# A change to a kernel

A Trainium2 kernel in raw Bass. Each change is traced through the code before it is run; then its result is given, and at the end why.

## The inputs

The reference program's inputs, by name, type and shape:

~~~text
x: float32 [8, 256, 128]
ctx_1024: float32 [8, 256, 128]
mask_BxS_ik0: int32 [8, 256]
mask_Bx1x1xS2_ff0: float32 [8, 1, 1, 256]
L0_ffn_W1: float32 [512, 128]
L0_ffn_b1: float32 [512]
L0_ffn_W2: float32 [128, 512]
L0_ffn_b2: float32 [128]
L1_xattn_Wq: float32 [128, 1024]
L1_xattn_Wkv: float32 [128, 2048]
L1_xattn_Wout: float32 [1024, 128]
L1_xattn_bout: float32 [128]
L1_ffn_bn_gamma: float32 [128]
L1_ffn_bn_beta: float32 [128]
L1_ffn_w_q: float32 [2048, 128]
L1_ffn_keys_p: float32 [8, 32, 2, 128]
L1_ffn_down: float32 [8192, 128]
L1_ffn_up: float32 [8192, 128]
L2_xattn_Wq: float32 [128, 128]
L2_xattn_bq: float32 [128]
L2_xattn_Wk: float32 [128, 128]
L2_xattn_bk: float32 [128]
L2_xattn_Wv: float32 [128, 128]
L2_xattn_bv: float32 [128]
L2_xattn_Wo: float32 [128, 128]
L2_xattn_bo: float32 [128]
L2_ffn_w_red: float32 [128, 16]
L2_ffn_wg: float32 [8, 16]
L2_ffn_W1: float32 [8, 128, 256]
L2_ffn_b1: float32 [8, 256]
L2_ffn_W2: float32 [8, 256, 128]
L2_ffn_b2: float32 [8, 128]
L3_xattn_Wq: float32 [128, 1024]
L3_xattn_Wk: float32 [128, 1024]
L3_xattn_Wv: float32 [128, 1024]
L3_xattn_Wo: float32 [1024, 128]
L3_ffn_gate_w: float32 [8, 128]
L3_ffn_we_gate: float32 [8, 128, 128]
L3_ffn_we_up: float32 [8, 128, 128]
L3_ffn_we_down: float32 [8, 128, 128]
L3_ffn_ws_gate: float32 [256, 128]
L3_ffn_ws_up: float32 [256, 128]
L3_ffn_ws_down: float32 [128, 256]
~~~

## The kernel

This version passes the check below. Parts that the changes do not touch are left out, as marked.

~~~python
from contextlib import ExitStack
import concourse.bass as bass
from concourse import mybir
from concourse.alu_op_type import AluOpType as ALU
ACT = mybir.ActivationFunctionType
AX = mybir.AxisListType.X
F32 = mybir.dt.float32
BF16 = mybir.dt.bfloat16
I32 = mybir.dt.int32
U32 = mybir.dt.uint32
P = 128
D = 128
BATCH, SEQ = 8, 256
TOKENS = BATCH * SEQ
TILES = TOKENS // P
TPB = SEQ // P
HEADS = 16
PAIRS = HEADS // 2
STEPS = PAIRS // 2
BIG = 3.0e38
GROUP = 512
GROUPS = TOKENS // GROUP
TPG = GROUP // P
# ... lines 24 to 31 stand in the diff
    layer.ctx, layer.xn, layer.ln, layer.stat, layer.stages = c["ctx"], c["xn"], c["ln"], c["stat"], c["stages"]
class Wide:
    def __init__(self, kind, base, number):
        self.kind, self.wide, self.number = kind, True, number
        take_counts(self, base)
        self.pairs = number * BATCH * PAIRS
        self.batches, self.values = number * BATCH, number * BATCH * 4
        self.after = dict(base, ctx=base["ctx"] + BATCH, xn=base["xn"] + TPB * BATCH, ln=base["ln"] + BATCH,
                          stat=base["stat"] + 7 * BATCH, stages=base["stages"] + 1)
class Narrow:
    def __init__(self, kind, base, number):
        self.kind, self.wide, self.number = kind, False, number
        take_counts(self, base)
        self.after = dict(base, ctx=base["ctx"] + (BATCH if kind == "raw" else 0), xn=base["xn"] + TPB * BATCH, ln=base["ln"] + BATCH,
                          stat=base["stat"] + 7 * BATCH, stages=base["stages"] + 1)
    def g(self, b):
        return BATCH * self.number + b
    def lns(self, m):
        return BATCH * self.number + m + 1
def known_below(g, n):
    return isinstance(g, int) and g < n
def build(nc, w, out, layers):
    with ExitStack() as ctx:
        def sb(name, shape, dt=F32):
            return ctx.enter_context(nc.sbuf_tensor("sb_" + name, shape, dt))
        def sem(name):
            return ctx.enter_context(nc.semaphore(name))
        x = sb("x", [P, TILES, D])
        xn_all = sb("xn_all", [P, TILES, D])
        xnT_all = sb("xnT_all", [P, TOKENS])
        ident = sb("ident", [P, P])
        identB = sb("identB", [P, P], BF16)
        triB = sb("triB", [P, 2, P], BF16)
        onesB = sb("onesB", [P, P], BF16)
        headmask = sb("headmask", [P, HEADS])
# ... lines 67 to 75 stand in the diff
        ctxT_in = sb("ctxT_in", [P, SEQ])
        ctxT = sb("ctxT", [P, SEQ])
        xn = sb("xn", [P, TPB, D])
        xnT = sb("xnT", [P, SEQ])
        QT = sb("QT", [P, PAIRS, SEQ])
        KM = sb("KM", [P, PAIRS, 2, SEQ])
        VP = sb("VP", [P, TPB, HEADS, P])
        both = sb("both", [P, 4096])
        OT = sb("OT", [P, PAIRS, SEQ])
        flat_pt = (both[:, 0:2048], both[:, 2048:4096], KM[:].rearrange("p a b c -> p (a b c)")[:, 0:2048],
                   KM[:].rearrange("p a b c -> p (a b c)")[:, 2048:4096])
        KMS = QT[:, 0:4, :]
        KV = QT[:, 4:8, :].rearrange("p (b f) n -> p b f n", b=2)
        QA, OTN = OT[:, 0:4, :], OT[:, 4:8, :].rearrange("p a b -> p (a b)")
        flat_vp = VP[:].rearrange("p a b c -> p (a b c)")
        XA = flat_vp[:, 0:2048].rearrange("p (b i s d) -> p b i s d", b=2, i=TPB, s=4)
        VPN = flat_vp[:, 2048:4096].rearrange("p (b t s r c) -> p b t s r c", b=2, t=TPB, s=4, r=4)
# ... lines 93 to 99 left out
        QK = KM
        PRW = both[:].rearrange("p (g h i k) -> p g h i k", g=4, h=2, i=TPB)
        PTW = QT[:].rearrange("p a b -> p (a b)").rearrange("p (g h i q) -> p g h i q", g=2, h=2, i=TPB)
        VW = VP[:].rearrange("p a b c -> p (a b c)")[:, 0:2048].rearrange("p (i n) -> p i n", i=TPB)
# ... lines 104 to 107 left out
        rowmask = sb("rowmask", [P, TILES], I32)
# ... lines 109 to 116 left out
        WO3 = sb("WO3", [P, PAIRS, D])
        WQ2, WK2, WV2, WO2 = (sb(n, [P, D]) for n in ("WQ2", "WK2", "WV2", "WO2"))
        bq2, bk2 = (sb(n, [P, 1]) for n in ("bq2", "bk2"))
        bo1, bo2, bq2row = (sb(n, [P, D]) for n in ("bo1", "bo2", "bq2row"))
        bv2 = sb("bv2", [P, D])
        psum = ctx.enter_context(nc.psum_tensor("bank", [P, 8 * GROUP], F32))
        bank = [psum[:, i * GROUP:(i + 1) * GROUP] for i in range(8)]
        x_in, x_rest_in = sem("x_in"), sem("x_rest_in")
        const_in = sem("const_in")
        rowmask_in, keymask_in = sem("rowmask_in"), sem("keymask_in")
        rowpen_ready = sem("rowpen_ready")
        w_in = [sem(f"w_in{i}") for i in range(8)]
        ctx_in, nat_in, ctx_all_in = sem("ctx_in"), sem("nat_in"), sem("ctx_all_in")
        pre_done, pre_out = sem("pre_done"), sem("pre_out")
        n_half, n_copied = sem("n_half"), sem("n_copied")
        out_done = sem("out_done")
        setup_done = sem("setup_done")
# ... lines 134 to 140 stand in the diff
        n_ln, n_xnT, n_kq, n_kq_out, n_vq = sem("n_ln"), sem("n_xnT"), sem("n_kq"), sem("n_kq_out"), sem("n_vq")
        n_km, n_ka, n_xa, n_vp, n_masks = sem("n_km"), sem("n_ka"), sem("n_xa"), sem("n_vp"), sem("n_masks")
        n_s, n_max, n_t, n_qa, n_st = sem("n_s"), sem("n_max"), sem("n_t"), sem("n_qa"), sem("n_st")
        n_exp, n_av, n_ot, n_back = sem("n_exp"), sem("n_av"), sem("n_ot"), sem("n_back")
        n_inv, n_fin, n_out = sem("n_inv"), sem("n_fin"), sem("n_out")
        n_biased, n_added, n_added0 = sem("n_biased"), sem("n_added"), sem("n_added0")
        wq_ready = sem("wq_ready")
        w_scores, w_pen, w_neg, w_exp = sem("w_scores"), sem("w_pen"), sem("w_neg"), sem("w_exp")
        w_turn = sem("w_turn")
        w_inv, w_norm, w_turned = sem("w_inv"), sem("w_norm"), sem("w_turned")
        w_pt = [sem("w_pt0"), sem("w_pt1")]
        w_av, w_ot = sem("w_av"), sem("w_ot")
        w_qk, w_qk_out, w_v, w_v_out = sem("w_qk"), sem("w_qk_out"), sem("w_v"), sem("w_v_out")
        w_ln, w_ln_out, w_out, w_added = sem("w_ln"), sem("w_ln_out"), sem("w_out"), sem("w_added")
# ... lines 155 to 175 stand in the diff
        for kind in kinds[:layers]:
            if kind.startswith("ffn"):
                plan.append(FeedForward(kind, now))
            elif kind in ("rows", "keys"):
                plan.append(Wide(kind, now, ("rows", "keys").index(kind)))
# ... lines 181 to 187 stand in the diff
                A.zeros = zeros
        ctxT_v = w["ctxT"]
        ctxN_v = w["ctx"]
        ffn = feed_forward(nc, ctx, sb, sem, S, w)
        keys_all = ffn.WKQ[:].rearrange("p a b -> p (a b)")
        block = ctx.enter_context(nc.Block())
        layer_of = {k: i for i, k in enumerate(kinds)}
        weights = {"rows": (WQ1, WK1, WV1, WO1), "keys": (WQ3, WK3, WV3, WO3), "bias": (WQ2, WK2, WV2, WO2)}
        @block.sync
        def _(sp):
            sp.dma_start(x[:, 0:TPB, :], w["x"][:, 0:TPB, :]).then_inc(x_in, 16)
            sp.dma_start(ctxT_in[:], ctxT_v[:, 0:SEQ]).then_inc(ctx_in, 16)
            for dst, name in ((headmask, "headmask"), (ident, "ident"), (identB, "identB"), (triB, "triB")):
                sp.dma_start(dst[:], w[name]).then_inc(const_in, 16)
            sp.dma_start(x[:, TPB:TILES, :], w["x"][:, TPB:TILES, :]).then_inc(x_rest_in, 16)
            sp.dma_start(ctxN, ctxN_v[0]).then_inc(nat_in, 16)
            ffn.loads(sp, "ffn0")
# ... lines 205 to 214 left out
            for A in layers_attn:
                more = A is not layers_attn[-1]
                if A.kind == "keys":
                    sp.wait_ge(ffn.lnT_done, 3 * GROUPS)
                    sp.dma_start(keymask, w["keymask"].broadcast_to([P, TOKENS])).then_inc(keymask_in, 16)
                if A.kind == "bias":
                    sp.wait_ge(stage_done, A.stages - 1)
# ... lines 222 to 232 left out
                if A is layers_attn[0]:
                    for kind, pairs in layer_weights:
                        if kind.startswith("ffn"):
                            ffn.loads(sp, kind)
# ... lines 237 to 241 left out
            for kind, pairs in layer_weights:
                sp.wait_ge(w_in[layer_of[kind]], 16 * (len(pairs) or ffn.n_loads(kind)))
            sp.wait_ge(w_in[1], 16 * ffn.n_loads("ffn0"))
# ... lines 245 to 247 left out
            if plan[-1].kind == "ffn3":
                for g in range(GROUPS):
                    sp.wait_ge(ffn.added[3], g + 2)
                    tiles = slice(TPG * g, TPG * g + TPG)
                    sp.dma_start(out[:, tiles, :], x[:, tiles, :]).then_inc(out_done, 16)
                sp.wait_ge(out_done, 16 * GROUPS)
            else:
                sp.wait_ge(stage_done, len(plan))
# ... lines 256 to 267 left out
        def narrow_tensor(pe, A):
            WQ, WK, WV, WO = weights.get(A.kind, (None,) * 4)
            biased_kind = A.kind == "bias"
            def turn_norm(m):
                pe.wait_ge(xn_ready, A.xn + TPB * m + TPB)
# ... lines 273 to 336 left out
            def turn_queries(b):
# ... lines 338 to 341 left out
                for half_ in range(2):
                    for s in range(2):
                        for i in range(TPB):
                            at = s * SEQ + (0 if i == 1 else P)
                            last = pe.transpose(bank[4 + half_][:, at:at + P], XA[:, b % 2, i, 2 * half_ + s, :],
# ... lines 347 to 396 left out
            def turn_back(b, half_):
                pe.wait_ge(n_ot, 2 * A.g(b) + half_ + 1)
                pe.wait_ge(n_exp, 3 * A.g(b) + 3)
                for s in range(2):
                    for i in range(TPB):
                        at = (2 * half_ + s) * SEQ + (0 if i == 1 else P)
                        to = s * SEQ + i * P
                        last = pe.transpose(bank[6 + half_][:, to:to + P], OTN[:, at:at + P], ident[:])
# ... lines 405 to 407 left out
            if A.stages:
                pe.wait_ge(stage_done, A.stages)
            else:
                pe.wait_ge(const_in, 16 * 4)
            pe.wait_ge(zeros_done, A.zeros)
# ... lines 413 to 455 left out
        def narrow_scalar(act, A):
# ... lines 457 to 485 left out
            def copy_half(n, k):
                at = 3 * A.g(n) + k
                act.wait_ge(n_s, at + 1)
                if 3 * n + k >= 2:
                    act.wait_ge(n_max, at - 1)
                act.activation(halves[:, at % 2, :], psum[:, 2 * GROUP:4 * GROUP], ACT.Copy).then_inc(n_copied, 1)
# ... lines 492 to 511 left out
            if A.stages:
                act.wait_ge(stage_done, A.stages)
# ... lines 514 to 539 left out
        def narrow_vector(dve, A, following):
            biased_kind = A.kind == "bias"
            def normalise(m):
                dve.wait_ge(newton_step, LN_CHAIN * (A.ln + m + 1))
# ... lines 544 to 547 left out
                for i in range(TPB):
                    dve.tensor_scalar(xn[:, i, :], x[:, TPB * m + i, :], mv[:, i, 0:1], rstd[:, i:i + 1],
                                      ALU.subtract, ALU.mult).then_inc(xn_ready, 1)
# ... lines 551 to 553 left out
            def queries(m):
# ... lines 555 to 557 left out
                for i in range(TPB):
                    last = dve.tensor_tensor(own_queries(m, i),
                                             bank[2][:, SEQ + i * P:SEQ + (i + 1) * P].rearrange(
                                                 "p (r s c) -> p r s c", r=4, s=4),
                                             bq2row[:].rearrange("p (r s c) -> p r s c", r=4, s=4), ALU.add)
                last.then_inc(n_xa, 1)
            def add_out(b, where):
# ... lines 565 to 567 left out
                dve.tensor_tensor(xb, where[:, 0:SEQ].rearrange("p (i d) -> p i d", i=TPB), xb, ALU.add)\
                   .then_inc(n_added, 1)
            def maxima(n, k):
                at = 3 * A.g(n) + k
                dve.wait_ge(n_s, at + 1)
# ... lines 573 to 575 left out
                dve.wait_ge(n_copied, at + 1)
                reduce_half(n, k, 2, halves[:, at % 2, :]).then_inc(n_max, 1)
# ... lines 578 to 588 left out
            def finish(b, half_):
# ... lines 590 to 597 left out
                for s in range(2):
                    last = dve.tensor_tensor(own[:, 2 * half_ + s], src[:, s, :, :, 0:8],
                                             inv[:, s].unsqueeze(3).broadcast_to([P, TPB, 4, 8]), ALU.mult)
                last.then_inc(n_fin, 1)
            if not A.stages:
# ... lines 603 to 605 left out
                dve.tensor_reduce(slabmask[:], headmask[:].rearrange("p (r s) -> p s r", s=4), AX, ALU.add)\
                   .then_inc(n_masks, 1)
                dve.tensor_reduce(oneat[:], ident[:].rearrange("p (r c) -> p c r", c=32)[:, 0:32:16, :], AX, ALU.add)\
                   .then_inc(n_masks, 1)
                dve.wait_ge(n_masks, 2)
                dve.tensor_scalar(notat[:], oneat[:], -1.0, 1.0, ALU.mult, ALU.add).then_inc(n_masks, 1)
# ... lines 612 to 614 left out
            dve.wait_ge(zeros_done, A.zeros)
# ... lines 616 to 642 left out
            if biased_kind:
                for back in range(BATCH - 3, BATCH):
                    add_out(back, bank[2 + back % 2])
                    if back == BATCH - 2 and following:
                        dve.wait_ge(n_added, back + 1)
                        ffn.early_stats(dve, following)
                dve.wait_ge(n_added, BATCH)
            else:
                if following:
                    dve.wait_ge(n_added0, BATCH - 1)
                    ffn.early_stats(dve, following)
                dve.wait_ge(n_added0, BATCH)
            dve.nop().then_inc(stage_done, 1)
        def narrow_pool(pool, A):
            biased_kind = A.kind == "bias"
            def key_forms(m):
# ... lines 659 to 665 left out
                for s in range(4):
                    last = pool.tensor_scalar(KMS[:, s, :], src, slabmask[:, s:s + 1], zero1[:],
                                              ALU.mult, ALU.add)
# ... lines 669 to 671 left out
                for half_ in range(2):
                    at = 1 - half_
                    last = pool.tensor_scalar(KV[:, m % 2, half_, :], src, notat[:, at:at + 1], oneat[:, at:at + 1],
                                              ALU.mult, ALU.add)
                last.then_inc(n_ka, 1)
            def own_parts(m):
                pool.wait_ge(xn_ready, A.xn + TPB * m + TPB)
# ... lines 679 to 683 left out
            def own_values(m):
# ... lines 685 to 689 left out
                    pool.wait_ge(n_av, 2 * A.g(m - 2) + 2)
                for kt in range(TPB):
                    to = VPN[:, m % 2, kt, :, :, 0:8].rearrange("p s r c -> p r s c")
                    if biased_kind:
                        last = pool.tensor_tensor(to, values_all[:, TPB * m + kt, :].rearrange(
                            "p (r s c) -> p r s c", r=4, s=4),
                            bv2[:].rearrange("p (r s c) -> p r s c", r=4, s=4), ALU.add)
                    else:
                        last = pool.tensor_copy(to, ctxN[:, kt, :].rearrange("p (r s c) -> p r s c", r=4, s=4))
                last.then_inc(n_vp, 1)
            def bias_residual(m):
                pool.wait_ge(xn_ready, A.xn + TPB * m + TPB)
                xb = x[:, TPB * m:TPB * m + TPB, :]
                pool.tensor_tensor(xb, xb, bo2[:].unsqueeze(1).broadcast_to([P, TPB, D]), ALU.add).then_inc(n_biased, 1)
            def add_heads(b):
                pool.wait_ge(n_fin, 2 * A.g(b) + 2)
# ... lines 706 to 716 stand in the diff
                pool.wait_ge(w_in[layer_of[A.kind]], 16 * 9)
                key_forms(0)
                bias_residual(0)
            else:
                key_forms(0)
                own_parts(0)
            own_values(0)
# ... lines 724 to 730 stand in the diff
                        bias_residual(m)
                    key_forms(m)
                    own_values(m)
                if b >= 0 and not biased_kind:
                    add_heads(b)
        def clear(pool, A):
            pool.memset(VP[:], 0.0).then_inc(zeros_done, 1)
            pool.wait_ge(zeros_done, A.zeros - 1)
            pool.memset(VPN[:].rearrange("p b t s r c -> p (b t s r) c")[:, :, 8:9], 1.0).then_inc(zeros_done, 1)
        def wide_parts(eng, step):
            for u in range(STEPS):
                step("first", 0, u)
            with eng.Fori(1, BATCH - 1) as b:
                for u in range(STEPS):
                    step("loop", b, u)
            for u in range(STEPS):
                step("last", BATCH - 1, u)
# ... lines 748 to 751 left out
        def wide_tensor(pe, A):
# ... lines 753 to 757 left out
            def norm(b):
                pe.wait_ge(xn_ready, A.xn + TPB * b + TPB)
# ... lines 760 to 840 left out
            def step(part, b, u):
                more, behind = part != "last", part != "first"
# ... lines 843 to 868 left out
            pe.wait_ge(stage_done, A.stages)
# ... lines 870 to 875 left out
            wide_parts(pe, step)
# ... lines 877 to 882 left out
        def wide_scalar(act, A):
# ... lines 884 to 914 left out
            def step(part, b, u):
                more, behind = part != "last", part != "first"
# ... lines 917 to 930 left out
            act.wait_ge(stage_done, A.stages)
            queries_keys(0, 1)
            wide_parts(act, step)
# ... lines 934 to 938 left out
        def wide_vector(dve, A, following):
# ... lines 940 to 946 left out
            def normalise(b):
                dve.wait_ge(newton_step, LN_CHAIN * (A.ln + b + 1))
                for i in range(TPB):
                    dve.tensor_scalar(xn[:, i, :], x[:, TPB * b + i, :], mv[:, i, 0:1], rstd[:, i:i + 1],
                                      ALU.subtract, ALU.mult).then_inc(xn_ready, 1)
# ... lines 952 to 965 left out
            def add_out(b):
# ... lines 967 to 970 left out
                dve.tensor_tensor(xb, bank[7][:, 0:SEQ].rearrange("p (i d) -> p i d", i=TPB), xb, ALU.add)\
                   .then_inc(w_added, 1)
            def maxima(b, t):
# ... lines 974 to 982 left out
                for i in range(TPB):
                    mask = pen[:, i:i + 1].broadcast_to([P, SEQ]) if A.kind == "rows" else pen[:]
                    for h in range(2):
                        dve.tensor_tensor_reduce(PRW[:, t % 4, h, i, :], s[:, h, i, :], mask, -1.0, BIG, ALU.add,
# ... lines 987 to 998 left out
            def step(part, b, u):
                more, behind = part != "last", part != "first"
# ... lines 1001 to 1029 left out
            if A.kind == "rows":
                dve.wait_ge(rowmask_in, 16)
                dve.tensor_scalar(rowpen[:], rowmask[:], -1.0, PENALTY, ALU.add, ALU.mult).then_inc(rowpen_ready, 1)
# ... lines 1033 to 1037 left out
            norm_out(0)
            queries_keys(0, 0)
            values(0, 0)
            wide_parts(dve, step)
            last_b = BATCH - 1
            copy_pt(last_b, 6)
            copy_pt(last_b, 7)
            if following:
                ffn.early_stats(dve, following)
            add_out(last_b)
            dve.wait_ge(w_added, A.batches + BATCH)
            dve.nop().then_inc(stage_done, 1)
        def wide_pool(pool, A):
            def step(part, b, u):
                for t in (2 * u, 2 * u + 1):
                    pool.wait_ge(w_inv, A.pairs + PAIRS * b + t + 1)
                    for i in range(TPB):
# ... lines 1055 to 1068 stand in the diff
        @block.tensor
        def _(pe):
            for A in plan:
                if isinstance(A, Wide):
                    wide_tensor(pe, A)
                elif isinstance(A, Narrow):
                    narrow_tensor(pe, A)
                else:
                    ffn.tensor(pe, A)
        @block.scalar
        def _(act):
            for A in plan:
                if isinstance(A, Wide):
                    wide_scalar(act, A)
                elif isinstance(A, Narrow):
                    narrow_scalar(act, A)
                else:
                    ffn.scalar(act, A)
        def norm_stats(dve, A, b):
            base = A.stat + 7 * b
            for i in range(TPB):
                dve.bn_stats(stats[:, i, :], x[:, TPB * b + i, :]).then_inc(stat_step, 1)
            dve.wait_ge(stat_step, base + 2)
            own_wait(dve)
# ... lines 1093 to 1099 stand in the diff
        def start_vector(dve, A):
            if A.kind != "bias":
                take_context(dve, A, 0)
            norm_stats(dve, A, 0)
        @block.vector
        def _(dve):
            ffn.setup_vector(dve)
            for A, following in zip(plan, plan[1:] + [None]):
                if isinstance(A, Wide):
                    wide_vector(dve, A, following)
                elif isinstance(A, Narrow):
# ... lines 1111 to 1131 stand in the diff
                pool.wait_ge(w_in[layer_of[A.kind]], 16 * WIDE_LOADS[A.kind])
                pool.tensor_scalar(wq[:], wq[:], 64 ** -0.5, 1.0, ALU.mult, ALU.mult).then_inc(wq_ready, 1)
            else:
                clear(pool, A)
        @block.gpsimd
        def _(pool):
            for A, following in zip(plan, plan[1:] + [None]):
                if isinstance(A, Wide):
                    wide_pool(pool, A)
# ... lines 1141 to 1147 stand in the diff
        take_counts(self, base)
        self.index = int(kind[3:])
        norms = 3 if kind == "ffn1" else 2
        self.after = dict(base, xn=base["xn"] + TILES, ln=base["ln"] + norms,
                          stat=base["stat"] + 2 * TILES + 6 + (GROUPS + 4 if norms == 3 else 0),
                          stages=base["stages"] + 1)
EARLY = TILES - TPB
NE_USED = 1024
CHUNKS = NE_USED // P
PK_HEADS, NK, TOPK = 8, 32, 8
BANDS = ((0, 1, 8, 0), (1, 2, 4, 8), (2, 4, 2, 12), (4, 8, 1, 16))
CANDIDATES = 20
EXPERTS = 8
CAPACITY = 640
# ... lines 1162 to 1170 stand in the diff
    abssum = sb("abssum", [P, 2])
    onesF = sb("onesF", [P, P])
    half, neghalf = sb("half", [P, 2]), sb("neghalf", [P, 2])
    above, below = OT[:, 0:2, :].rearrange("p a b -> p (a b)"), OT[:, 2:4, :].rearrange("p a b -> p (a b)")
    absjunk = OT[:, 4:6, :].rearrange("p a b -> p (a b)")
    hidden = QT[:].rearrange("p a b -> p (a b)").rearrange("p (s n) -> p s n", s=4)
    WKQ, keysT = sb("WKQ", [P, 16, P]), sb("keysT", [P, 512])
    AK = QT[:, 0:2, :].rearrange("p a b -> p (a b)")
    downT, up = sb("downT", [P, NE_USED]), sb("up", [P, CHUNKS, D])
    gamma, beta = sb("gamma", [P, 1]), sb("beta", [P, 1])
    bnstats, bnmv = sb("bnstats", [P, GROUPS, 6]), sb("bnmv", [P, 2])
    bn_a, bn_c = sb("bn_a", [P, 1]), sb("bn_c", [P, 1])
    xbT = QT[:, 2, :].rearrange("p (a b) -> p a b", a=2)
    sims = OT[:].rearrange("p a b -> p (a b)").rearrange("p (g n) -> p g n", g=4)
    top = sb("top", [P, 2, 16, TOPK])
    combos = QT[:, 4, 0:PK_HEADS * CANDIDATES].rearrange("p (h n) -> p h n", h=PK_HEADS)
    best = sb("best", [P, 2, PK_HEADS, TOPK])
    pairsum = KM[:].rearrange("p a b c -> p (a b c)").rearrange("p (r n) -> p r n", r=4)
    gated = both[:].rearrange("p (r n) -> p r n", r=4)
# ... lines 1190 to 1202 left out
    before = sb("before", [P, P], BF16)
    gt = {n: sb("g_" + n, [P, TILES, EXPERTS]) for n in ("lg", "m8", "e8", "idxf", "oh1", "oh2", "comb", "t1", "pre", "r")}
    idx8 = sb("idx8", [P, TILES, EXPERTS], U32)
# ... lines 1206 to 1209 left out
    act_ring = both[:, 0:2048].rearrange("p (r n) -> p r n", r=4)
    gated_ring = both[:, 2048:4096].rearrange("p (r n) -> p r n", r=4)
    shared_u = VP[:].rearrange("p a b c -> p (a b c)")[:, 0:2048].rearrange("p (r n) -> p r n", r=4)
    first_acts = [KM[:].rearrange("p a b c -> p (a b c)")[:, n * GROUP:(n + 1) * GROUP] for n in range(8)]
    first_acts += [VP[:].rearrange("p a b c -> p (a b c)")[:, n * GROUP:(n + 1) * GROUP] for n in range(8)]
    shared_out = OT[:].rearrange("p (g a) b -> p g (a b)", g=GROUPS)
# ... lines 1216 to 1245 left out
    sh_down, sh_out, sh_added = sem("sh_down"), sem("sh_out"), sem("sh_added")
    class Programs:
        pass
    F = Programs()
    F.lnT_done, F.added, F.WKQ, F.sums = lnT_done, added, WKQ, mixed
    lists = {
        "ffn0": ((W1T, "W1T"), (W2T, "W2T"), (b1c, "b1c"), (b2c, "b2c")),
        "ffn1": ((WKQ, "WKQ"), (keysT, "keysT"), (downT, "downT"), (up, "up"), (gamma, "gamma"), (beta, "beta")),
        "ffn2": ((F1, "F1"), (F2, "F2"), (f1b, "f1b"), (b2pad, "b2pad"), (wredT, "wredT"), (wg, "wg"),
                 (sel, "sel"), (iota8, "iota8")),
        "ffn3": ((gateW[:, 1, :], "gateW3"), (WG, "WG"), (WU, "WU"), (WD, "WD"), (SG, "SG"), (SU, "SU"), (SD, "SD"),
                 (before, "before")),
    }
    layer_no = {"ffn0": 1, "ffn1": 3, "ffn2": 5, "ffn3": 7}
    def loads(sp, kind):
        for dst, name in lists[kind]:
# ... lines 1262 to 1279 stand in the diff
                dve.tensor_scalar(xn_all[:, i, :], x[:, i, :], mv[:, i, 0:1], rstd[:, i:i + 1],
                                  ALU.subtract, ALU.mult).then_inc(xn_ready, 1)
    def norm_tensor(pe, A):
        for g in range(GROUPS):
            pe.wait_ge(xn_ready, A.xn + TPG * (g + 1))
            for i in range(TPG):
                last = pe.transpose(bank[g][:, i * P:(i + 1) * P], xn_all[:, TPG * g + i, :], ident[:])
            last.then_inc(lnT_done, 1)
    def norm_scalar(act, A):
        for g in range(GROUPS):
            act.wait_ge(lnT_done, GROUPS * A.index + g + 1)
            act.activation(xnT_all[:, g * GROUP:(g + 1) * GROUP], bank[g][:], ACT.Copy).then_inc(xnT_ready, 1)
    def back_tensor(pe, A, g, home):
        pe.wait_ge(outT_ready[A.index], g + 1)
        pe.wait_ge(added[A.index], g + 1)
        for i in range(TPG):
            last = pe.transpose(home[:, i * P:(i + 1) * P], outT[:, i * P:(i + 1) * P], ident[:])
        last.then_inc(back_done[A.index], 1)
    def add_vector(dve, A, g, home):
# ... lines 1299 to 1302 left out
        dve.tensor_tensor(xg, home[:].rearrange("p (i d) -> p i d", i=TPG), xg, ALU.add).then_inc(added[A.index], 1)
    def known_zero(g):
        return isinstance(g, int) and g == 0
    def groups(eng, body):
        body(0)
        with eng.Fori(1, GROUPS) as g:
            body(g)
    def with_adds(dve, A, home, body, before_last):
# ... lines 1311 to 1313 left out
        add_vector(dve, A, GROUPS - 1, home)
    def tensor0(pe, A):
        pe.wait_ge(setup_done, 2)
# ... lines 1317 to 1320 left out
        def body(g):
            if known_zero(g):
                pe.wait_ge(xnT_ready, GROUPS * A.index + GROUPS)
# ... lines 1324 to 1339 left out
        back_tensor(pe, A, GROUPS - 1, bank[5])
# ... lines 1341 to 1357 left out
    def vector0(dve, A, before_last):
        def ternary():
            dve.wait_ge(abs_sum, 1)
            dve.tensor_scalar(half[:], bank[6][:, 0:2], 1.0 / (512 * D), 1e-8, ALU.mult, ALU.max)\
               .then_inc(scale_ready, 1)
            dve.wait_ge(scale_ready, 1)
            dve.tensor_scalar(neghalf[:], half[:], -0.5, None, ALU.mult).then_inc(scale_ready, 1)
            dve.wait_ge(scale_ready, 2)
            dve.tensor_scalar(half[:], half[:], 0.5, None, ALU.mult).then_inc(scale_ready, 1)
            dve.wait_ge(scale_ready, 3)
            for n, wt in enumerate((W1T, W2T)):
# ... lines 1369 to 1375 left out
                dve.tensor_tensor(wt[:], wt[:], below, ALU.add).then_inc(tern_step, 1)
# ... lines 1377 to 1383 left out
    def steps1(eng, step):
        far = TILES
        for t in range(TPG):
            step(t, far, t, t)
        with eng.Fori(1, GROUPS - 1) as g:
            for t in range(TPG):
                step(far, far, TPG * g + t, t)
        for t in range(TPG):
            step(far, TPG - 1 - t, TILES - TPG + t, t)
# ... lines 1393 to 1396 left out
    def tensor1(pe, A):
# ... lines 1398 to 1421 left out
        def step(first, last_, i, t):
# ... lines 1423 to 1445 left out
        pe.wait_ge(xnT_ready, GROUPS * A.index + GROUPS)
# ... lines 1447 to 1452 left out
        steps1(pe, step)
# ... lines 1454 to 1457 left out
    def scalar1(act, A):
# ... lines 1459 to 1482 left out
        def step(first, last_, i, t):
# ... lines 1484 to 1501 left out
        steps1(act, step)
    def pool1(pool, A):
        def step(first, last_, i, t):
            pool.wait_ge(sims_ready, i + 1)
            s = sims[:, t % 4, :].rearrange("p (h q k) -> p h q k", h=PK_HEADS, q=2)
            for h in range(PK_HEADS):
                if first > 0 or h >= 4:
                    pool.wait_ge(gated_ready, PK_HEADS * i + h - 3)
                dst = pairsum[:, h % 4, :].rearrange("p (i j) -> p i j", i=NK)
                pool.tensor_tensor(dst, s[:, h, 0, :].unsqueeze(2).broadcast_to([P, NK, NK]),
                                   s[:, h, 1, :].unsqueeze(1).broadcast_to([P, NK, NK]), ALU.add)\
                    .then_inc(sum_ready, 1)
        steps1(pool, step)
    def vector1(dve, A, before_last):
        norm_vector(dve, A)
        dve.wait_ge(xnT_ready, GROUPS * A.index + GROUPS)
        for g in range(GROUPS):
            dve.bn_stats(bnstats[:, g, :], xnT_all[:, g * GROUP:(g + 1) * GROUP]).then_inc(stat_step, 1)
        at = A.stat + 2 * TILES + 6
# ... lines 1521 to 1527 stand in the diff
        dve.tensor_tensor(bn_a[:], rstd[:, 0:1], gamma[:], ALU.mult).then_inc(bn_step, 1)
        dve.wait_ge(bn_step, 1)
        dve.tensor_tensor(bn_c[:], bnmv[:, 0:1], bn_a[:], ALU.mult).then_inc(bn_step, 1)
        dve.wait_ge(bn_step, 2)
        dve.tensor_tensor(bn_c[:], beta[:], bn_c[:], ALU.subtract).then_inc(bn_ready, 1)
        def tops(i, t, lo, hi):
            if lo == 0:
                dve.wait_ge(sims_ready, i + 1)
                S["own_wait"](dve)
            for n in range(lo, hi):
                dve.max(top[:, t % 2, n, :], sims[:, t % 4, n * NK:(n + 1) * NK]).then_inc(top_done, 1)
        def combine(i, t):
            dve.wait_ge(top_done, 16 * i + 16)
            pair = top[:, t % 2].rearrange("p (h q) k -> p h q k", q=2)
            for lo, hi, n, at in BANDS:
                dst = combos[:, :, at:at + (hi - lo) * n].rearrange("p h (a b) -> p h a b", b=n)
                dve.tensor_tensor(dst, pair[:, :, 0, lo:hi].unsqueeze(3).broadcast_to([P, PK_HEADS, hi - lo, n]),
                                  pair[:, :, 1, 0:n].unsqueeze(2).broadcast_to([P, PK_HEADS, hi - lo, n]), ALU.add)\
                   .then_inc(combos_done, 1)
        def bests(i, t, lo, hi):
            if lo == 0:
                dve.wait_ge(combos_done, len(BANDS) * (i + 1))
                S["own_wait"](dve, 1)
            for h in range(lo, hi):
                dve.max(best[:, t % 2, h, :], combos[:, h, :]).then_inc(best_done, 1)
        def mix(i, t):
            dve.wait_ge(wT_done, PK_HEADS * i + PK_HEADS)
            dve.wait_ge(act_ready[1], 2 * i + 2)
            for half_ in range(2):
                hg = HG[:, t % 2, 4 * half_:4 * half_ + 4, :]
                wt = bank[4 + half_][:].rearrange("p (c n) -> p c n", c=4)
                dve.tensor_tensor(hg, wt, hg, ALU.mult).then_inc(mixed, 1)
        def add_tile(i):
            dve.wait_ge(back_done[1], i + 1)
            xi = x[:, bass.ds(i, 1), :].rearrange("p a d -> p (a d)")
            dve.tensor_tensor(xi, bank[7][:, 0:D], xi, ALU.add).then_inc(added[1], 1)
        def step(first, last_, i, t):
            dve.wait_ge(best_done, PK_HEADS * i + PK_HEADS)
            for h in range(PK_HEADS):
# ... lines 1567 to 1570 left out
                dve.scalar_tensor_tensor(out=gated[:, h % 4, :], in0=pairsum[:, h % 4, :],
                                         scalar=best[:, t % 2, h, TOPK - 1:TOPK], in1=sig_bank(h),
                                         op0=ALU.is_ge, op1=ALU.mult).then_inc(gated_ready, 1)
# ... lines 1574 to 1588 left out
        steps1(dve, step)
# ... lines 1590 to 1600 left out
    def up3(pe, g, n):
        if known_zero(g) and n < 2:
            pe.wait_ge(sh_act, 2 * GROUPS - 1 + n)
# ... lines 1604 to 1635 left out
    def pool3(pool, A):
        def product(q):
# ... lines 1638 to 1640 left out
            pool.tensor_tensor(gated_ring[:, q % 4, :], shared_u[:, q % 4, :], act_ring[:, q % 4, :], ALU.mult)\
                .then_inc(sh_prod, 1)
        def add(g):
            pool.wait_ge(sh_out, g + 1)
            xg = x[:, TPG * g:TPG * g + TPG, :]
            pool.tensor_tensor(xg, xg, shared_out[:, g, :].rearrange("p (i d) -> p i d", i=TPG), ALU.add)\
                .then_inc(sh_added, 1)
        for q in range(2 * GROUPS):
            product(q)
            if q >= 5 and q % 2 == 1:
                add((q - 5) // 2)
        add(GROUPS - 2)
        add(GROUPS - 1)
    def gate_logits(pe, A):
        k = A.index - 2
        for i in range(TILES):
            if i % TPG == 0:
                pe.wait_ge(xnT_ready, GROUPS * A.index + i // TPG + 1)
# ... lines 1659 to 1686 left out
    def gate_vector(dve, A):
# ... lines 1688 to 1713 left out
        if k == 1:
            link(dve.tensor_tensor(oh2[:], wide(gt["idxf"][:, :, 1]), iota, ALU.is_equal))
            dve.tensor_tensor(picks[:], oh1[:], oh2[:], ALU.add).then_inc(count_done, 1)
        dve.wait_ge(gexp_done, k + 1)
        link(dve.tensor_reduce(gs["z"][:], e8[:], AX, ALU.add))
        link(dve.reciprocal(gs["zi"][:], gs["z"][:]))
        if k == 0:
            link(dve.tensor_tensor(comb[:], oh1[:], wide(gs["zi"][:]), ALU.mult))
        else:
            link(dve.tensor_tensor(gs["p1"][:], e8[:, :, 0], gs["zi"][:], ALU.mult))
            link(dve.tensor_tensor(gs["p2"][:], e8[:, :, 1], gs["zi"][:], ALU.mult))
            link(dve.tensor_tensor(gs["den"][:], gs["p1"][:], gs["p2"][:], ALU.add))
            link(dve.tensor_scalar(gs["den"][:], gs["den"][:], 1e-20, None, ALU.add))
            link(dve.reciprocal(gs["di"][:], gs["den"][:]))
            link(dve.tensor_tensor(gs["w1"][:], gs["p1"][:], gs["di"][:], ALU.mult))
            link(dve.tensor_tensor(gs["w2"][:], gs["p2"][:], gs["di"][:], ALU.mult))
            link(dve.tensor_tensor(oh1[:], oh1[:], wide(gs["w1"][:]), ALU.mult))
            link(dve.tensor_tensor(oh2[:], oh2[:], wide(gs["w2"][:]), ALU.mult))
            link(dve.tensor_tensor(comb[:], oh1[:], oh2[:], ALU.add))
# ... lines 1733 to 1736 left out
            link(dve.tensor_tensor(comb[:], comb[:], pre[:], ALU.mult))
# ... lines 1738 to 1755 left out
    def prepare_vector(dve):
        dve.wait_ge(w_in[5], 16 * len(lists["ffn2"]))
        dve.tensor_tensor(wsq[:], wg[:], wg[:], ALU.mult).then_inc(gate_w_step, 1)
        dve.wait_ge(gate_w_step, 1)
        dve.tensor_reduce(wnorm[:, 0:1], wsq[:], AX, ALU.add).then_inc(gate_w_step, 1)
# ... lines 1761 to 1765 left out
        dve.tensor_scalar(wgn[:], wg[:], wnorm[:, 3:4], None, ALU.mult).then_inc(gate_w_step, 2)
# ... lines 1767 to 1781 left out
    def tensor2(pe, A):
# ... lines 1783 to 1814 left out
        back_tensor(pe, A, GROUPS - 1, bank[7])
# ... lines 1816 to 1836 left out
    def vector2(dve, A, before_last):
# ... lines 1838 to 1840 left out
        def body(g):
            for n in range(16):
# ... lines 1843 to 1848 left out
                dve.tensor_tensor(gated_ring[:, n % 4, :], bank[4 + n // 2 % 2][:], acts, ALU.mult)\
# ... lines 1850 to 1853 left out
    def tensor3(pe, A):
# ... lines 1855 to 1870 left out
        pe.wait_ge(sh_out, GROUPS - 1)
# ... lines 1872 to 1875 left out
        def body(g):
            for n in range(EXPERTS):
                if known_zero(g) and n == 1:
                    pe.wait_ge(sh_out, GROUPS)
# ... lines 1880 to 1890 left out
        back_tensor(pe, A, GROUPS - 1, bank[7])
# ... lines 1892 to 1921 left out
    def vector3(dve, A, before_last):
# ... lines 1923 to 1925 left out
        def body(g):
            for n in range(EXPERTS):
# ... lines 1928 to 1934 left out
                dve.tensor_tensor(shared_u[:, n % 4, :], up_bank[:], act_ring[:, n % 4, :], ALU.mult)\
                   .then_inc(prod_step, 1)
                dve.wait_ge(prod_step, EXPERTS * g + n + 1)
                dve.wait_ge(bc_done[1], EXPERTS * g + n + 1)
                dve.tensor_tensor(gated_ring[:, n % 4, :], bank[4 + n % 2][:], shared_u[:, n % 4, :],
                                  ALU.mult).then_inc(gated_done[1], 1)
                if n == 1 and not known_zero(g):
                    add_vector(dve, A, g - 1, bank[7])
        with_adds(dve, A, bank[7], body, before_last)
    def setup_vector(dve):
        dve.memset(onesB[:], 1.0).then_inc(setup_done, 1)
        dve.memset(onesF[:], 1.0).then_inc(setup_done, 1)
    def tensor(pe, A):
        pe.wait_ge(stage_done, A.stages)
        {"ffn0": tensor0, "ffn1": tensor1, "ffn2": tensor2, "ffn3": tensor3}[A.kind](pe, A)
    def scalar(act, A):
        act.wait_ge(stage_done, A.stages)
        {"ffn0": scalar0, "ffn1": scalar1, "ffn2": scalar2, "ffn3": scalar3}[A.kind](act, A)
    def vector(dve, A, before_last):
# ... lines 1954 to 1966 stand in the diff
    F.early_stats = early_stats
    F.n_loads = lambda kind: len(lists[kind])
    F.loads, F.setup_vector, F.tensor, F.scalar, F.vector, F.pool = loads, setup_vector, tensor, scalar, vector, pool
    return F
def kernel(**inputs):
    import ml_dtypes
    import numpy as np
    import concourse.bacc as bacc
    from concourse.bass_utils import run_bass_kernel_spmd
    a, outs = lay_out(np, ml_dtypes, **{k: np.asarray(v) for k, v in inputs.items()})
    nc = bacc.Bacc("TRN2", target_bir_lowering=False, num_devices=1)
    w = {n: nc.dram_tensor("in_" + n, v.shape, mybir.dt.from_np(v.dtype), kind="ExternalInput").ap()
         for n, v in a.items()}
    out = nc.dram_tensor("out_x", outs, F32, kind="ExternalOutput").ap()
    build(nc, w, out, len(LAYERS))
    r = run_bass_kernel_spmd(nc, [{"in_" + n: v for n, v in a.items()}], core_ids=[0])
    y = r.results[0]["out_x"]
    return y.transpose(1, 0, 2).reshape(BATCH, SEQ, D)
def lay_out(np, ml_dtypes, **i):
# ... lines 1986 to 1990 left out
    sel = np.zeros((P, EXPERTS, P), np.float32)
    for e in range(EXPERTS):
        sel[[e, 32 + e, 64 + e], e, :] = 1.0
    b2pad = np.zeros((P, D), np.float32)
# ... lines 1995 to 2022 left out
        before=(np.arange(P)[:, None] < np.arange(P)[None, :]).astype(bf),
# ... lines 2024 to 2031 left out
~~~

## The check

Each version is built for the chip and then run in the instruction-level simulator with its race detector on. The run must end, and the outputs must be finite and agree with the reference within bounds. A version can fail by a data race, a semaphore race, a deadlock, NaN or inf, wrong values, a read of memory that it has not written, or a refusal by the build. The simulator fills memory that was never written with NaN and refuses most reads of bytes that still belong to an earlier tile.

## Change 1, to the kernel above

~~~diff
--- before.py
+++ after.py
@@ -24,8 +24,7 @@
 EPS = 1e-5
 PENALTY = 1.0e6
 RSQRT_SEED = float(0x5F3759DF)
-NEWTON = 3
-LN_CHAIN = 4 * NEWTON
+LN_CHAIN = 2
 WIDE_LOADS = {"rows": 5, "keys": 4}
 LAYERS = ["raw", "ffn0", "rows", "ffn1", "bias", "ffn2", "keys", "ffn3"]
 def take_counts(layer, c):
@@ -67,9 +66,6 @@
         stats = sb("stats", [P, TILES, 6])
         mv = sb("mv", [P, TILES, 2])
         veps = sb("veps", [P, TILES])
-        vhalf = sb("vhalf", [P, TILES])
-        vbits = sb("vbits", [P, TILES], U32)
-        c15 = sb("c15", [P, TILES])
         scratch = sb("scratch", [P, 2])
         rstd = sb("rstd", [P, TILES])
         ntmp = sb("ntmp", [P, TILES])
@@ -134,7 +130,6 @@
         zeros_done = sem("zeros_done")
         stage_done = sem("stage_done")
         stat_step = sem("stat_step")
-        seed_ready = sem("seed_ready")
         newton_step = sem("newton_step")
         xn_ready = sem("xn_ready")
         ctx_ready = sem("ctx_ready")
@@ -155,21 +150,24 @@
         biased = sem("biased")
         def own_wait(dve, cell=0):
             dve.memset(scratch[:, cell:cell + 1], 0.0)
-        def seed(dve, variance, lo, hi, at):
-            dve.tensor_scalar(veps[:, lo:hi], variance, EPS, None, ALU.add).then_inc(stat_step, 1)
-            dve.tensor_scalar(vhalf[:, lo:hi], variance, EPS, -0.5, ALU.add, ALU.mult).then_inc(stat_step, 1)
+        def inverse_std(dve, variance, lo, hi, at, ln):
+            v, y, a = veps[:, lo:hi], rstd[:, lo:hi], ntmp[:, lo:hi]
+            dve.tensor_scalar(v, variance, EPS, None, ALU.add).then_inc(stat_step, 1)
+            dve.tensor_scalar(y, variance, EPS, -0.5, ALU.add, ALU.mult).then_inc(stat_step, 1)
             dve.wait_ge(stat_step, at + 2)
-            dve.tensor_scalar(vbits[:, lo:hi], veps[:, lo:hi].bitcast(U32), 1, None,
-                              ALU.logical_shift_right).then_inc(stat_step, 1)
+            dve.tensor_tensor(a, y, y, ALU.mult).then_inc(stat_step, 1)
             dve.wait_ge(stat_step, at + 3)
-            dve.tensor_scalar(rstd[:, lo:hi].bitcast(I32), vbits[:, lo:hi], -1.0, RSQRT_SEED,
-                              ALU.mult, ALU.add).then_inc(seed_ready, 1)
+            dve.scalar_tensor_tensor(out=a, in0=a, scalar=-0.5, in1=v, op0=ALU.mult, op1=ALU.mult)\
+               .then_inc(newton_step, 1)
+            dve.wait_ge(newton_step, LN_CHAIN * ln + 1)
+            dve.scalar_tensor_tensor(out=y, in0=a, scalar=1.5, in1=y, op0=ALU.add, op1=ALU.mult)\
+               .then_inc(newton_step, 1)
         S = dict(
             x=x, xn_all=xn_all, xnT_all=xnT_all, ident=ident, identB=identB, bank=bank, psum=psum, outT=outT, QT=QT, OT=OT,
-            both=both, KM=KM, VP=VP, stats=stats, mv=mv, veps=veps, vbits=vbits, rstd=rstd,
+            both=both, KM=KM, VP=VP, stats=stats, mv=mv, rstd=rstd,
             onesB=onesB, w_in=w_in, const_in=const_in, stat_step=stat_step,
-            seed_ready=seed_ready, newton_step=newton_step, xn_ready=xn_ready, stage_done=stage_done,
-            setup_done=setup_done, seed=seed, own_wait=own_wait)
+            newton_step=newton_step, xn_ready=xn_ready, stage_done=stage_done,
+            setup_done=setup_done, inverse_std=inverse_std, own_wait=own_wait)
         zero = {k: 0 for k in ("ctx", "xn", "ln", "stat", "stages")}
         kinds = LAYERS
         plan, now = [], zero
@@ -181,7 +179,7 @@
             else:
                 plan.append(Narrow(kind, now, ("raw", "bias").index(kind)))
             now = plan[-1].after
-        zeros = 2
+        zeros = 1
         for A in plan:
             if isinstance(A, Narrow):
                 zeros += 2
@@ -706,11 +704,9 @@
                 xb = x[:, TPB * b:TPB * b + TPB, :]
                 pool.tensor_tensor(xb, xb, heads_all[:, TPB * b:TPB * b + TPB, :], ALU.add).then_inc(n_added0, 1)
             if not A.stages:
-                pool.memset(c15[:], 1.5).then_inc(zeros_done, 1)
                 pool.memset(zero1[:], 0.0).then_inc(zeros_done, 1)
-                pool.wait_ge(zeros_done, 2)
+                pool.wait_ge(zeros_done, 1)
                 clear(pool, A)
-            rsqrt(pool, 0, TPB, A.ln)
             if not A.stages:
                 pool.wait_ge(n_masks, 3)
             if biased_kind:
@@ -724,7 +720,6 @@
             for b in narrow_steps():
                 m = b + 2
                 if m < BATCH:
-                    rsqrt(pool, 0, TPB, A.ln + m)
                     if not biased_kind:
                         own_parts(m)
                     else:
@@ -1055,14 +1050,11 @@
                         p = PRW[:, t % 4, :, i, :]
                         pool.tensor_tensor(p, p, winv[:, t % 4, :, i:i + 1].broadcast_to([P, 2, SEQ]),
                                            ALU.mult).then_inc(w_norm, 1)
-                if u == 0 and part != "last":
-                    rsqrt(pool, 0, TPB, A.ln + b + 1)
                 if u == 1 and A.kind == "rows":
                     pool.wait_ge(xn_ready, A.xn + TPB * b + TPB)
                     xb = x[:, bass.ds(TPB * b, TPB), :]
                     pool.tensor_tensor(xb, xb, bo1[:].unsqueeze(1).broadcast_to([P, TPB, D]), ALU.add)\
                         .then_inc(biased, 1)
-            rsqrt(pool, 0, TPB, A.ln)
             if A.kind == "rows":
                 pool.wait_ge(w_in[layer_of[A.kind]], 16 * WIDE_LOADS[A.kind])
             wide_parts(pool, step)
@@ -1093,7 +1085,7 @@
             for i in range(TPB):
                 dve.bn_aggr(mv[:, i, :], stats[:, i, :]).then_inc(stat_step, 1)
             dve.wait_ge(stat_step, base + 4)
-            seed(dve, mv[:, 0:TPB, 1], 0, TPB, base + 4)
+            inverse_std(dve, mv[:, 0:TPB, 1], 0, TPB, base + 4, A.ln + b)
         def take_context(dve, A, b):
             dve.wait_ge(ctx_in, 16 * (A.ctx + b + 1))
             dve.tensor_copy(ctxT[:], ctxT_in[:]).then_inc(ctx_ready, 1)
@@ -1111,21 +1103,6 @@
                     narrow_vector(dve, A, following)
                 else:
                     ffn.vector(dve, A, lambda: following and start_vector(dve, following))
-        def rsqrt(pool, lo, hi, ln, rounds=range(NEWTON)):
-            step = LN_CHAIN * ln
-            if 0 in rounds:
-                pool.wait_ge(seed_ready, ln + 1)
-            y, a = rstd[:, lo:hi], ntmp[:, lo:hi]
-            for k in rounds:
-                if k:
-                    pool.wait_ge(newton_step, step + 4 * k)
-                pool.tensor_tensor(a, y, y, ALU.mult).then_inc(newton_step, 1)
-                pool.wait_ge(newton_step, step + 4 * k + 1)
-                pool.tensor_tensor(a, a, vhalf[:, lo:hi], ALU.mult).then_inc(newton_step, 1)
-                pool.wait_ge(newton_step, step + 4 * k + 2)
-                pool.tensor_tensor(a, a, c15[:, lo:hi], ALU.add).then_inc(newton_step, 1)
-                pool.wait_ge(newton_step, step + 4 * k + 3)
-                pool.tensor_tensor(y, y, a, ALU.mult).then_inc(newton_step, 1)
         def ready_next(pool, A):
             if A.wide:
                 wq = weights[A.kind][0]
@@ -1141,7 +1118,7 @@
                 elif isinstance(A, Narrow):
                     narrow_pool(pool, A)
                 else:
-                    ffn.pool(pool, A, rsqrt, lambda: following and ready_next(pool, following))
+                    ffn.pool(pool, A, lambda: following and ready_next(pool, following))
 class FeedForward:
     def __init__(self, kind, base):
         self.kind = kind
@@ -1162,9 +1139,9 @@
 def feed_forward(nc, ctx, sb, sem, S, w):
     x, xn_all, xnT_all, ident, identB = (S[n] for n in ("x", "xn_all", "xnT_all", "ident", "identB"))
     bank, outT, QT, OT, both, KM, VP = (S[n] for n in ("bank", "outT", "QT", "OT", "both", "KM", "VP"))
-    stats, mv, veps, vbits, rstd = (S[n] for n in ("stats", "mv", "veps", "vbits", "rstd"))
+    stats, mv, rstd = (S[n] for n in ("stats", "mv", "rstd"))
     onesB, w_in, const_in, psum = S["onesB"], S["w_in"], S["const_in"], S["psum"]
-    stat_step, seed_ready, newton_step, xn_ready = (S[n] for n in ("stat_step", "seed_ready", "newton_step", "xn_ready"))
+    stat_step, newton_step, xn_ready = (S[n] for n in ("stat_step", "newton_step", "xn_ready"))
     stage_done, setup_done = S["stage_done"], S["setup_done"]
     W1T, W2T = sb("W1T", [P, 512]), sb("W2T", [P, 512])
     b1c, b2c = sb("b1c", [P, 4]), sb("b2c", [P, 1])
@@ -1262,18 +1239,18 @@
             sp.dma_start(dst if name == "gateW3" else dst[:], w[name]).then_inc(w_in[layer_no[kind]], 16)
     def weights_in(eng, A):
         eng.wait_ge(w_in[layer_no[A.kind]], 16 * len(lists[A.kind]))
-    def tile_stats(dve, lo, hi, at):
+    def tile_stats(dve, lo, hi, at, ln):
         for i in range(lo, hi):
             dve.bn_stats(stats[:, i, :], x[:, i, :]).then_inc(stat_step, 1)
         dve.wait_ge(stat_step, at + hi - lo)
         for i in range(lo, hi):
             dve.bn_aggr(mv[:, i, :], stats[:, i, :]).then_inc(stat_step, 1)
         dve.wait_ge(stat_step, at + 2 * (hi - lo))
-        S["seed"](dve, mv[:, lo:hi, 1], lo, hi, at + 2 * (hi - lo))
+        S["inverse_std"](dve, mv[:, lo:hi, 1], lo, hi, at + 2 * (hi - lo), ln)
     def early_stats(dve, A):
-        tile_stats(dve, 0, EARLY, A.stat)
+        tile_stats(dve, 0, EARLY, A.stat, A.ln)
     def norm_vector(dve, A):
-        tile_stats(dve, EARLY, TILES, A.stat + 2 * EARLY + 3)
+        tile_stats(dve, EARLY, TILES, A.stat + 2 * EARLY + 3, A.ln + 1)
         for n, (lo, hi) in enumerate(((0, EARLY), (EARLY, TILES))):
             dve.wait_ge(newton_step, LN_CHAIN * (A.ln + n + 1))
             for i in range(lo, hi):
@@ -1521,7 +1498,7 @@
         dve.wait_ge(stat_step, at + GROUPS)
         dve.bn_aggr(bnmv[:], bnstats[:].rearrange("p g s -> p (g s)")).then_inc(stat_step, 1)
         dve.wait_ge(stat_step, at + GROUPS + 1)
-        S["seed"](dve, bnmv[:, 1:2], 0, 1, at + GROUPS + 1)
+        S["inverse_std"](dve, bnmv[:, 1:2], 0, 1, at + GROUPS + 1, A.ln + 2)
         prepare_vector(dve)
         dve.wait_ge(newton_step, LN_CHAIN * (A.ln + 3))
         weights_in(dve, A)
@@ -1954,13 +1931,10 @@
         {"ffn0": vector0, "ffn1": vector1, "ffn2": vector2, "ffn3": vector3}[A.kind](dve, A, before_last)
         dve.wait_ge(added[A.index], TILES if A.kind == "ffn1" else GROUPS + 1)
         dve.nop().then_inc(stage_done, 1)
-    def pool(pool_, A, rsqrt, clear_next):
-        rsqrt(pool_, 0, EARLY, A.ln)
-        rsqrt(pool_, EARLY, TILES, A.ln + 1)
+    def pool(pool_, A, clear_next):
         pool_.wait_ge(stage_done, A.stages)
         clear_next()
         if A.kind == "ffn1":
-            rsqrt(pool_, 0, 1, A.ln + 2)
             pool1(pool_, A)
         if A.kind == "ffn3":
             pool3(pool_, A)
~~~

### Trace

1. Hunks in order.
- `LN_CHAIN` becomes 2 and `NEWTON` goes.
- `vhalf`, `vbits`, `c15` and the semaphore `seed_ready` go.
- `seed` becomes `inverse_std`, all on the vector engine, writing `veps`, `rstd`, `ntmp` and incrementing `stat_step` and `newton_step`.
- The `S` dictionary loses the removed names.
- `zeros` starts at 1.
- `narrow_pool` loses the `c15` memset and its `rsqrt` calls; its wait becomes `zeros_done` 1.
- `wide_pool` loses its `rsqrt` calls.
- `norm_stats` passes `A.ln + b`.
- The function `rsqrt` and the pool argument go.
- `tile_stats`, `early_stats`, `norm_vector` and `vector1` pass an `ln` number.
- The feed-forward `pool` loses its calls.

2. Counts of `stat_step`. For batch b, `norm_stats` starts at base = A.stat + 7b. Two `bn_stats` give base+2 and two `bn_aggr` give base+4. With at = base+4, the two `tensor_scalar` give at+2 and the square gives at+3, which is base+7. The plan's `7 * BATCH` agrees. In a feed-forward layer, `early_stats` gives 14+14+3 = 31, and `norm_vector` starts at `2 * EARLY + 3` = 31, then adds 2+2+3 = 7, for 38. `2 * TILES + 6` = 38. The batch norm of ffn1 adds GROUPS + 1 + 3 = 8, against `GROUPS + 4` = 8. All agree.

3. Counts of `newton_step`. Each call makes two increments. Does call ln wait for the right one? For ln 0 the wait is 1 and the end is 2; normalise(0) waits `LN_CHAIN * 1` = 2. For ln 5 the wait is 11, and normalise waits 12. The last attention batch of a first layer, ln 7, waits 15 and ends at 16. The next layer has ln base 8; its early call waits 17 and ends at 18, its late call waits 19 and ends at 20, and `norm_vector` waits 18 and then 20. For ffn1 the third call is `A.ln + 2`, and its reader waits 2(A.ln + 3). Every increment comes from the one vector queue, which the Trainium skill's PSUM page calls strict FIFO, and each threshold counts all increments up to its own producer. No other increment can fill it.

4. Hazards inside the chain. `v` and `y` are written, then `wait_ge(stat_step, at + 2)` covers both before `a = y*y`. `wait_ge(stat_step, at + 3)` covers `a` before the first `scalar_tensor_tensor`. `wait_ge(newton_step, LN_CHAIN * ln + 1)` covers `a` before the last instruction. The readers in `normalise` wait for the final `y`. The skill's vector page says a same-engine read after write needs such a semaphore, and each one has it.

5. Reuse of `rstd` and `ntmp`. Could batch b+1's `y` overwrite `rstd[:, 0:2]` while someone still reads batch b's? The printed readers of `rstd` outside `inverse_std` are `normalise`, `norm_vector` and `bn_a`, all vector instructions issued earlier, and before each new `y` the vector engine waits on `stat_step` for `bn_stats` and `bn_aggr` issued after those readers, which covers them. With the pool's use of it gone, no printed cross-engine reader or writer of either buffer remains. `early_stats` uses 0:14 and the late call 14:16, which are disjoint. The third call in ffn1 writes column 0 after the wait on `xnT_ready`, which needs all transposes and hence all of `xn_all`.

6. `zeros_done`. Start at 1; the raw layer adds 2, so A.zeros = 3. The pool memsets `zero1` (1) and waits 1. `clear` memsets VP (2), waits `A.zeros - 1` = 2, and memsets VPN's column (3). The readers wait 3. The bias layer adds 2 and reaches 5, with an inner wait of 4. These agree.

7. Did a removed pool wait order something else? `rsqrt` waited on `seed_ready`. In the narrow layer `own_parts` and `bias_residual` begin with a wait on `xn_ready`. In the wide rows layer the add of `bo1` waits `xn_ready` at A.xn + TPB*b + TPB, which follows the statistics of x. The feed-forward pool still waits `stage_done` before clearing. The top of `key_forms` is not printed, so its own waits cannot be judged there; for its constants the `zeros_done` wait of 1 and `n_masks` 3 remain printed.

8. Operands. `scalar_tensor_tensor` has fp32 tensors in SBUF, all on partition 0, immediates -0.5 and 1.5, and equal shapes [P, hi-lo]. Its output is exactly one of its inputs, without an offset, so elements are not shifted. `mv[:, lo:hi, 1]` gives the same two-dimensional shape as before. `RSQRT_SEED` is left without a printed user, harmlessly. Whether an omitted line still uses `veps` or `vbits` inside `feed_forward` cannot be seen; no printed one does.

9. The arithmetic. What starts `y`? The line is `dve.tensor_scalar(y, variance, EPS, -0.5, ALU.add, ALU.mult)`. So y = -0.5·(variance + EPS), that is -0.5v. This was the old `vhalf`, not a reciprocal root; the old seed came from the shift of the bits and `RSQRT_SEED`, both removed. Then a = y² = 0.25v². Next a = (a · -0.5) · v = -0.125v³. Finally y = (a + 1.5)·y = -0.5v(1.5 - 0.125v³).
With v = 1, y = -0.5·1.375 = -0.6875 where 1 is wanted. With v = 2, y = -1·0.5 = -0.5 where 0.707 is wanted. With v = 0.25, y ≈ -0.187 where 2 is wanted. The last three instructions are one proper Newton step, y(1.5 - 0.5vy²), but one step from that start does not reach the root, and for v below about 2.3 the sign is negative.

10. Does anything cancel it? `xn` = (x - mean)·y feeds the queries of the raw layer and the feed-forward input. A token-dependent factor of about -0.69 flips attention scores and, in ffn0, the input itself. The batch norm of ffn1 would cancel a uniform scale but uses the same faulty function. The result is added to the residual `x`, so the error reaches the output. Could it overflow instead? The factor grows as v⁴/16, so a residual variance of 4 gives y = 13, and repeated layers could blow up; with ordinary variance near 1 to 2 the factor stays below 1.

11. Ranking. Ordering, counts and space close on the printed lines. The seed is wrong on every schedule, from the first layer. The forecast is finite outputs far from the reference; NaN or inf through growth of the residual is the lesser possibility.

Verdict before the run: it gives wrong values (chance of passing: 3 in 100).

### Result

The version produced NaN or inf.

~~~text
NonfiniteError: sb_bnstats has 2 nonfinite elements, 0.06510416666666666%
~~~

## Trying a fix

Step 9 found this fault, and step 10 named the growth. `sb_bnstats` holds [P, GROUPS, 6], 3072 elements, of which 2 are nonfinite: the ffn1 statistics met the overgrown values. The repair must start `y` near the reciprocal root; `ALU.mult` on the `y` line sets it off.

~~~diff
--- before.py
+++ after.py
@@ -154,5 +154,5 @@
             v, y, a = veps[:, lo:hi], rstd[:, lo:hi], ntmp[:, lo:hi]
             dve.tensor_scalar(v, variance, EPS, None, ALU.add).then_inc(stat_step, 1)
-            dve.tensor_scalar(y, variance, EPS, -0.5, ALU.add, ALU.mult).then_inc(stat_step, 1)
+            dve.tensor_scalar(y, variance, EPS, -0.5, ALU.add, ALU.pow).then_inc(stat_step, 1)
             dve.wait_ge(stat_step, at + 2)
             dve.tensor_tensor(a, y, y, ALU.mult).then_inc(stat_step, 1)
~~~

With `ALU.pow` the line gives (variance + EPS) to the power -0.5, and the unchanged Newton step refines it, for every caller including the batch norm. No count, buffer or wait moves, and EPS keeps the base positive. The remaining risks are that the build does not accept this operation on the vector engine, or that a second fault was hidden by the nonfinite values; both look small. Chance of passing: 90 in 100.

The patched version was refused by the build.

~~~text
DOES NOT COMPILE: (TensorScalarPtr: I-8640)Source Kernel "kernel:"File "kernel.py",line 156 [INTERNAL_ERROR] [NCC_IXCG864] ISA check failed
 6# 0x0000555F623C659B in bin/walrus_driver
[cut]
~~~

### A second try, on top of the first

The first try's cause holds, but its patch fell short. The message, cut at its end, names line 156 of `kernel.py`, which counts out to the patched `y` line: the ISA check refuses that `TensorScalarPtr`, so nothing ran. Its operand and EPS are as in the build that ran, and only `ALU.pow` was new. The seed must come from operations that this engine already ran: shift the bits of `v` right by one, then subtract them from `RSQRT_SEED`. That seed is only a few percent accurate, so one Newton step is too few; the earlier version took three. A repair supplies both on the vector engine. `a` can hold the shifted bits, since its first use as a square comes after the seed, so no removed buffer has to return.

~~~diff
--- before.py
+++ after.py
@@ -25,5 +25,5 @@
 PENALTY = 1.0e6
 RSQRT_SEED = float(0x5F3759DF)
-LN_CHAIN = 2
+LN_CHAIN = 9
 WIDE_LOADS = {"rows": 5, "keys": 4}
 LAYERS = ["raw", "ffn0", "rows", "ffn1", "bias", "ffn2", "keys", "ffn3"]
@@ -154,13 +154,21 @@
             v, y, a = veps[:, lo:hi], rstd[:, lo:hi], ntmp[:, lo:hi]
             dve.tensor_scalar(v, variance, EPS, None, ALU.add).then_inc(stat_step, 1)
-            dve.tensor_scalar(y, variance, EPS, -0.5, ALU.add, ALU.pow).then_inc(stat_step, 1)
+            dve.wait_ge(stat_step, at + 1)
+            dve.tensor_scalar(a.bitcast(U32), v.bitcast(U32), 1, None,
+                              ALU.logical_shift_right).then_inc(stat_step, 1)
             dve.wait_ge(stat_step, at + 2)
-            dve.tensor_tensor(a, y, y, ALU.mult).then_inc(stat_step, 1)
+            dve.tensor_scalar(y.bitcast(I32), a.bitcast(U32), -1.0, RSQRT_SEED,
+                              ALU.mult, ALU.add).then_inc(stat_step, 1)
             dve.wait_ge(stat_step, at + 3)
-            dve.scalar_tensor_tensor(out=a, in0=a, scalar=-0.5, in1=v, op0=ALU.mult, op1=ALU.mult)\
-               .then_inc(newton_step, 1)
-            dve.wait_ge(newton_step, LN_CHAIN * ln + 1)
-            dve.scalar_tensor_tensor(out=y, in0=a, scalar=1.5, in1=y, op0=ALU.add, op1=ALU.mult)\
-               .then_inc(newton_step, 1)
+            for k in range(0, LN_CHAIN, 3):
+                if k:
+                    dve.wait_ge(newton_step, LN_CHAIN * ln + k)
+                dve.tensor_tensor(a, y, y, ALU.mult).then_inc(newton_step, 1)
+                dve.wait_ge(newton_step, LN_CHAIN * ln + k + 1)
+                dve.scalar_tensor_tensor(out=a, in0=a, scalar=-0.5, in1=v, op0=ALU.mult, op1=ALU.mult)\
+                   .then_inc(newton_step, 1)
+                dve.wait_ge(newton_step, LN_CHAIN * ln + k + 2)
+                dve.scalar_tensor_tensor(out=y, in0=a, scalar=1.5, in1=y, op0=ALU.add, op1=ALU.mult)\
+                   .then_inc(newton_step, 1)
         S = dict(
             x=x, xn_all=xn_all, xnT_all=xnT_all, ident=ident, identB=identB, bank=bank, psum=psum, outT=outT, QT=QT, OT=OT,
~~~

The seed and the three steps repeat the earlier arithmetic, and every operation was accepted on this engine before. `stat_step` still rises by 3 per call; `newton_step` rises by 9, matching `LN_CHAIN`, and all printed readers scale with it. Each read after write has its wait, and no space is added. The risks are a left-out line with a fixed count, a bitcast view of `ntmp`, or a later fault hidden so far. Chance of passing: 90 in 100.

The patched version passed the check.

The run confirms the bit seed with three Newton rounds in the simulator; the patched version was not run on a chip. It cures the fault and keeps the work on the vector engine without the removed buffers, but gives up the two-step `LN_CHAIN`. "one Newton step is too few" was tested by no run: no version with one step from this seed was tried. Nor did any run show that the seed "must come from operations that this engine already ran"; that was the safe choice, and apart from `ALU.pow`, which the build refused, no other was tried.

## Why change 1 failed

The deciding rule is arithmetic: one Newton step can be relied on to come close to the root only from a start already near it, and the start -0.5v is negative for every variance. Before the change, the shift and the `RSQRT_SEED` line gave a positive start near the root, and `rsqrt` took three rounds from it. The skill's vector page gives fp32 compute, so a chip would compute the same wrong factor (not run). The first try met a second rule: the build's ISA check must accept the operation, and it refused `ALU.pow` there.

The trace in hindsight. Step 9 found the real fault and its numbers recount correctly. Step 10 saw that repeated layers could blow up, but then wrote that "with ordinary variance near 1 to 2 the factor stays below 1", and step 11 ranked finite wrong values first. That variance was assumed for every layer, though nothing printed bounds `x` after faulty layers have added to it.

The printed code spoke against the assumption. `LAYERS` puts `raw`, `ffn0` and `rows` before `ffn1`, each normalising with this factor and adding into `x`. Step 10's own figure, 13 at variance 4, already shows growth; the factor passes 1 once v exceeds about 2.6, and for large v the normalised data grows as v to the power 4.5, over 16. The squares that `bn_stats` likely takes over `xnT_all` are a further amplifier that no step tested, since step 10 asked of the batch norm only whether it cancels a scale, and noted that it uses the same faulty function.

The input values are not printed, so overflow could be ranked first but not proved. Steps 2 and 3, the counts of `stat_step` and `newton_step`, hold. The patched version keeps the three increments of `stat_step` per call and raises those of `newton_step` to nine.

To carry over. When a Newton iteration is shortened, check what value it starts from. If the wrong factor grows with a high power of the variance and feeds a residual, follow its size through the later layers before choosing between wrong values and overflow.
